# A change to a kernel

A Trainium2 kernel in raw Bass. Each change is traced through the code before it is run; then its result is given, and at the end why.

## The inputs

From the reference program:

~~~python
kernel_name = 'mk_adj_preln_d4_adj_r2_9f3f6d'
~~~

The reference program's inputs, by name, type and shape:

~~~text
x: float32 [8, 1024, 64]
adj: float32 [1024, 1024]
L0_gnn_H: float32 [1024, 64]
L0_gnn_W: float32 [64, 64]
L0_gnn_W_ind: float32 [64, 64]
L0_gnn_a_node: float32 [64]
L0_gnn_a_gn: float32 [64]
L0_gnn_a_ge: float32 [64]
L0_gnn_fcW: float32 [64, 128]
L0_gnn_fcb: float32 [128]
L0_gnn_av: float32 [128]
L1_gnn_W: float32 [64, 64]
L1_gnn_a: float32 [128]
L2_gnn_net_params: float32 [8192]
L3_gnn_Wh: float32 [8, 64, 128]
L3_gnn_bh: float32 [8, 128]
L3_gnn_W_out: float32 [1024, 64]
L3_gnn_b_out: float32 [64]
~~~

## The kernel

This version passes the check below. Parts that the changes do not touch are left out, as marked.

~~~python
from contextlib import ExitStack, contextmanager
import concourse.bass as bass
from concourse import mybir
ALU = mybir.AluOpType
ACT = mybir.ActivationFunctionType
F32 = mybir.dt.float32
F32R = mybir.dt.float32r
BF16 = mybir.dt.bfloat16
AX = mybir.AxisListType.X
P = 128
B, N, F = 8, 1024, 64
NT = N // P
HALF = N // 2
QUARTER = N // 4
HEADS, HID = 8, 128
NEG = -2.0 ** 53
# ... lines 17 to 20 left out
    def __init__(self, eng, sem, base=0):
        self.eng, self.sem, self.base, self.n = eng, sem, base, 0
# ... lines 23 to 28 left out
    before = nc.snapshot_sems()
# ... lines 30 to 34 left out
def layer_norm(nc, m, name, g):
    with ExitStack() as ctx:
# ... lines 37 to 39 left out
        sq = ctx.enter_context(nc.sbuf_tensor(name + "_sq", [P, rows, F], F32))
# ... lines 41 to 49 left out
        cleared = nc.alloc_semaphore(name + "_cleared")
# ... lines 51 to 95 left out
def last_attention(nc, m, w, d, x_saved):
# ... lines 97 to 102 left out
    RING = 4
    with ExitStack() as ctx:
        def sb(n, shape, dt=F32):
            return ctx.enter_context(nc.sbuf_tensor(f"{name}_{n}", shape, dt))
        def sem(n):
            return nc.alloc_semaphore(f"{name}_{n}")
        wh_t, wz, wo, bias, weights_t = w.wh_t, w.wz, w.wo, w.bias, w.weights_t
# ... lines 110 to 116 left out
        row_sum = sb("row_sum", [P, 2, NT])
# ... lines 118 to 144 left out
        weights_loaded = sem("weights_loaded")
# ... lines 146 to 424 left out
        def _(dve):
            def split_rows(n, part):
                dve.wait_ge(x_hi_ready, 2 * n + part + 1)
                cols = slice(part * HALF, (part + 1) * HALF)
# ... lines 429 to 443 left out
            def mask_tile(i):
# ... lines 445 to 448 left out
                if g < HEAD_UNITS:
                    mask, scale = m.mask[:, t, :], m.row_scale[:, t, g // HEADS:g // HEADS + 1]
                else:
                    b = g - HEAD_UNITS
                    dve.wait_ge(mask_built, b * NT + t + 1)
                    mask, scale = masks[:, t % 4, :], row_flag[:, b, t:t + 1]
# ... lines 455 to 508 left out
        def _(act):
            def round_rows(n, part):
                act.wait_ge(x_turned, 2 * n + part + 1)
                act.copy(xs[:, n % 2, part * HALF:(part + 1) * HALF],
                         m.ps_low[:, prep_bank(n, part), :]).then_inc(x_hi_ready, 1)
# ... lines 514 to 545 left out
            def final_activate(g):
# ... lines 547 to 553 left out
                for t in range(NT):
                    cols = slice(t * F, (t + 1) * F)
                    act.activation(hidden[:, cols], m.ps_low[:, 0, cols], ACT.Relu,
                                   scale=inv_high[:, g % 2, t:t + 1])
                    ins = act.activation(share[:, cols], m.ps_low[:, 0, cols], ACT.Identity,
                                         scale=inv_low[:, g % 2, t:t + 1])
# ... lines 560 to 576 left out
            def take_rows(b):
                act.wait_ge(rows_turned, b + 1)
                act.copy(m.h[:, :, b, :].rearrange("p (h c) f -> p h c f", h=2),
                         m.ps_low[:, 1, :].rearrange("p (c h f) -> p h c f", h=2, f=F)).then_inc(rows_back, 1)
# ... lines 581 to 679 left out
def project(nc, m, ctx, name, weight, width, dests):
    turned = ctx.enter_context(nc.sbuf_tensor(name + "_turned", [P, B // 2, N], F32))
# ... lines 682 to 729 left out
        self.nc, self.ctx, self.name, self.clear, self.loads = nc, ctx, name, [], []
# ... lines 731 to 737 left out
        for row, col, src in parts:
# ... lines 739 to 749 left out
    g.member_rows = g.buffer("member_rows", [P, NT, F])
    g.member_cols = g.buffer("member_cols", [P, N])
# ... lines 752 to 774 left out
    g.weights_t = g.buffer("weights_t", [P, 2, N // 32, NT, 32])
# ... lines 776 to 786 left out
def graph_layer(nc, m, g):
    QB = B // 2
    with ExitStack() as ctx:
        def sb(n, shape, dt=F32):
            return ctx.enter_context(nc.sbuf_tensor(f"gl_{n}", shape, dt))
        def sem(n):
            return nc.alloc_semaphore(f"gl_{n}")
        mean, var = sb("mean", [P, QB, NT, 2]), sb("var", [P, QB, NT, 2])
        sq = sb("sq", [P, 2, NT, 2, F])
        turned = sb("turned", [P, 2, N])
# ... lines 797 to 804 left out
        counts = sb("counts", [B, N])
        cleared, weights_loaded = sem("cleared"), sem("weights_loaded")
# ... lines 807 to 810 left out
        projected, rounded, parted = (
            [sem(f"projected{r}") for r in range(2)], [sem(f"rounded{r}") for r in range(2)],
            [sem(f"parted{r}") for r in range(2)])
        mixed, mix_bent = sem("mixed"), sem("mix_bent")
# ... lines 815 to 818 left out
        counted, counts_taken, counts_turned, marked = (
            sem("counted"), sem("counts_taken"), sem("counts_turned"), sem("marked"))
        block = ctx.enter_context(nc.Block())
        def pair(q):
            return slice(2 * q, 2 * q + 2)
        def half(k):
            return slice(k * HALF, (k + 1) * HALF)
        def tiles(k):
            return slice(4 * k, 4 * k + 4)
        def project_bank(r):
            return m.ps_score[:, 1 - r, :].rearrange("p (t c) -> p t c", c=P)
        def mix_bank(q, k):
            return m.ps_low[:, q % 2 * 2 + k, :]
# ... lines 832 to 843 left out
        def _(pe):
# ... lines 845 to 899 left out
            def count(j):
                pe.wait_ge(lives_ready, j + 1)
                for k in range(2):
                    ins = pe.matmul(m.ps_score[0:B, 0, half(k)], lives[:, j, :], m.adj_t[:, j, half(k)],
                                    start=(j == 0), stop=(j == NT - 1))
                if j == NT - 1:
                    ins.then_inc(counted, 1)
# ... lines 907 to 937 left out
        def _(act):
            def square(q):
                act.wait_ge(centred, q + 1)
                act.activation(sq[:, q % 2, :, :, :], m.h[:, :, pair(q), :], ACT.Square).then_inc(squared, 1)
            def root(q):
                act.wait_ge(var_ready, q + 1)
                act.activation(var[:, q, :, :], var[:, q, :, :], ACT.Sqrt).then_inc(std_ready, 1)
            def copy_turned(q):
                act.wait_ge(x_turned, q + 1)
                if q >= 2:
                    act.wait_ge(projected[0], 2 * (q - 1))
                act.copy(turned[:, q % 2, :], m.ps_score[:, 0, :]).then_inc(x_copied, 1)
# ... lines 950 to 997 left out
        def _(dve):
            link = Chain(dve, step)
            def centre(q):
                x, h, mu = m.x[:, :, pair(q), :], m.h[:, :, pair(q), :], mean[:, q, :, :]
                link(dve.tensor_reduce(mu, x, AX, ALU.add))
                link(dve.tensor_scalar(mu, mu, 1.0 / F, None, ALU.mult))
                dve.tensor_tensor(h, x, mu.unsqueeze(3).to_broadcast([P, NT, 2, F]), ALU.subtract)\
                   .then_inc(centred, 1)
            def spread(q):
# ... lines 1007 to 1010 left out
            def finish(q):
                s, h = var[:, q, :, :], m.h[:, :, pair(q), :]
                dve.wait_ge(std_ready, q + 1)
                link(dve.reciprocal(s, s))
                dve.wait_ge(centred, q + 1)
                dve.scalar_tensor_tensor(out=h, in0=h, scalar=0.0,
                                         in1=s.unsqueeze(3).to_broadcast([P, NT, 2, F]),
                                         op0=ALU.max, op1=ALU.mult).then_inc(normed, 1)
# ... lines 1019 to 1109 left out
def graph_attention_layer(nc, m, g):
    name = "gat"
    TILES = B * NT
    Q = 32
    NB = N // Q
    RING = 4
    STRETCH = (0, 6, 12, 18, 25, NB)
    with ExitStack() as ctx:
        def sb(n, shape, dt=F32):
            return ctx.enter_context(nc.sbuf_tensor(f"{name}_{n}", shape, dt))
        def sem(n):
            return nc.alloc_semaphore(f"{name}_{n}")
# ... lines 1122 to 1155 left out
        weights_t = sb("weights_t", [P, 2, NB, NT, Q])
# ... lines 1157 to 1161 left out
        row_sum = sb("row_sum", [P, 2, NT])
# ... lines 1163 to 1234 left out
        def _(pe):
            def add_row(i):
# ... lines 1237 to 1240 left out
                for half in range(2):
                    cols = slice(half * HALF, (half + 1) * HALF)
# ... lines 1243 to 1245 left out
            def open_banks(i):
                if i >= 2:
                    pe.wait_ge(masked_ready, i - 1)
                for half in range(2):
                    cols = slice(half * HALF, (half + 1) * HALF)
# ... lines 1251 to 1299 left out
        def _(dve):
            def mask_tile(i):
                u, t = i // NT, i % NT
                if by_pool(i):
                    dve.wait_ge(bent, i + 1)
                    dve.wait_ge(mask_raised, i + 1 - rowed(i))
                    mask = raised[:, t // 2, :]
                else:
                    dve.wait_ge(scores_ready, rowed(i))
                    mask = m.mask[:, t, :]
# ... lines 1310 to 1351 left out
        def _(act):
# ... lines 1353 to 1381 left out
            act.copy(e2_turned[:], m.ps_low[0:B * NT, 0, 0:P]).then_inc(e2_taken, 1)
# ... lines 1383 to 1385 left out
            act.copy(e2_parts[:], e2_flat[:]).then_inc(e2_hi, 1)
# ... lines 1387 to 1399 left out
        def _(pool):
# ... lines 1401 to 1417 left out
            for u in range(B + 2):
                if 1 <= u < B:
                    for t in range(1, NT, 2):
                        raise_mask(u * NT + t)
                if u >= 2:
# ... lines 1423 to 1462 stand in the diff
            return slice(k * HALF, (k + 1) * HALF)
        def tiles(k):
            return slice(4 * k, 4 * k + 4)
        def project_bank(k, lo, hi):
            return m.ps_low[:, 2 * k:2 * k + 2, :].rearrange("p a (c n) -> p (a c) n", n=2 * P)[:, :, lo:hi]
        def value_part(part, q, k):
# ... lines 1469 to 1489 stand in the diff
                pool.memset(c[:], 0.0).then_inc(cleared, 1)
            pool.memset(m.ident[:], 0.0).then_inc(pool_step, 1)
            pool.wait_ge(pool_step, 1)
            pool.affine_select(out=m.ident[:], in_=m.ident[:], compare_op=ALU.not_equal, fill=1.0,
                               base=0, pattern=[[-1, P]], channel_multiplier=1).then_inc(built, 1)
            pool.memset(an_w[:], 0.0).then_inc(built, 1)
            pool.memset(hyp.upper[:], 1.0).then_inc(pool_step, 1)
# ... lines 1497 to 1500 left out
            pool.wait_ge(weights_loaded, 16 * len(g.loads))
            pool.tensor_scalar(edge_mask[:], g.member_cols[:], 0.0, NEG, ALU.is_le, ALU.mult).then_inc(built, 1)
            pool.tensor_scalar(g.member_rows[:], g.member_rows[:], 0.0, NEG, ALU.is_le, ALU.mult)
            pool.wait_ge(built, 3)
            pool.tensor_scalar(g.member_cols[:], g.member_cols[:], 0.0, None, ALU.is_gt)
            for k in range(2):
# ... lines 1507 to 1559 stand in the diff
                for t in range(NT):
                    ins = pe.transpose(m.ps_score[:, 0, t * P:(t + 1) * P],
                                       scores[:, q % 2, t * P:(t + 1) * P], m.ident[:])
# ... lines 1563 to 1574 stand in the diff
            pe.matmul(m.ps_low[:, 0, 0:F], rows, vecs[:, 0:1].to_broadcast([F, F]), start=True, stop=True)
            pe.matmul(m.ps_low[:, 0, F:F + 1], rows, vecs[:, 1:2], start=True, stop=True)
            pe.matmul(m.ps_low[:, 0, P:P + F], vecs[:, 2:3].to_broadcast([F, P]), m.ident[0:F, 0:F],
                      start=True, stop=True).then_inc(folded, 1)
            pe.wait_ge(placed, 1)
            for q in range(QB):
# ... lines 1581 to 1600 stand in the diff
        def _(act):
            def square(q):
# ... lines 1603 to 1609 stand in the diff
                act.activation(var[:, q, :, :], var[:, q, :, :], ACT.Sqrt).then_inc(std_ready, 1)
# ... lines 1611 to 1628 stand in the diff
                    act.wait_ge(w_turned, q - 1)
                act.copy(scores[:, q % 2, :], m.ps_score[:, 1, :]).then_inc(taken, 1)
            def exp_scores(q):
                act.wait_ge(masked, q + 1)
                act.activation(scores[:, q % 2, :], scores[:, q % 2, :], ACT.Exp, scale=-1.0,
                               bias=neg_max[:, q:q + 1], accum_out=row_sum[:, q:q + 1]).then_inc(exp_ready, 1)
            def copy_weights(q):
                act.wait_ge(w_turned, q + 1)
                if q >= 2:
                    act.wait_ge(summed, q - 1)
# ... lines 1639 to 1664 stand in the diff
            def centre(q):
                x, h, mu = m.x[:, :, pair(q), :], m.h[:, :, pair(q), :], mean[:, q, :, :]
                dve.wait_ge(x_loaded[q], 16)
                link(dve.tensor_reduce(mu, x, AX, ALU.add))
                link(dve.tensor_scalar(mu, mu, 1.0 / F, None, ALU.mult))
                dve.tensor_tensor(h, x, mu.unsqueeze(3).to_broadcast([P, NT, 2, F]), ALU.subtract)\
                   .then_inc(centred, 1)
# ... lines 1672 to 1678 stand in the diff
                dve.wait_ge(std_ready, q + 1)
                link(dve.reciprocal(s, s))
                dve.wait_ge(centred, q + 1)
# ... lines 1682 to 1692 stand in the diff
                link(dve.scalar_tensor_tensor(out=s, in0=s, scalar=0.2, in1=s, op0=ALU.mult, op1=ALU.max))
                if q == 0:
                    dve.wait_ge(built, 3)
                dve.tensor_tensor_reduce(s, s, edge_mask[:], -1.0, HUGE, ALU.add, ALU.min,
                                         neg_max[:, q:q + 1]).then_inc(masked, 1)
            def take_gate(q):
                dve.wait_ge(gated, q + 1)
                dve.tensor_copy(hyp.gate[:, :, pair(q)],
                                m.ps_score[:, 0, 0:2 * NT].rearrange("p (t b) -> p t b", b=2)).then_inc(gate_taken, 1)
            def scale(q):
# ... lines 1703 to 1715 stand in the diff
            dve.wait_ge(built, 2)
            for k in range(2):
                rows = slice(k * F, (k + 1) * F)
# ... lines 1719 to 1743 stand in the diff
    fc_w = g.fc_w[:].rearrange("p (k f) -> p k f", k=2)
    with ExitStack() as part:
        def psb(n, shape, dt=F32):
            return part.enter_context(nc.sbuf_tensor(f"table_{n}", shape, dt))
        def sem(n):
            return nc.alloc_semaphore(f"table_{n}")
        elus = psb("elus", [P, B, F])
        elus_t = psb("elus_t", [F, B, P])
        hidden = psb("hidden", [P, B, P])
        pick_hi = psb("pick_hi", [P, B * F + 18], F32R)
        pick_all = psb("pick_all", [P, B * F + 18])
# ... lines 1755 to 1769 stand in the diff
        rank, members = hyp.rank, g.member_cols
        def mix_bank(t):
# ... lines 1772 to 1800 stand in the diff
                if t >= 2:
                    pe.wait_ge(divided, t - 1)
                for j in range(NT):
                    for part in (hyp.v_hi, hyp.v_lo):
                        ins = pe.matmul(mix_bank(t), m.adj_t[:, j, t * P:(t + 1) * P], part[:, j, :],
                                        start=(j == 0 and part is hyp.v_hi),
                                        stop=(j == NT - 1 and part is hyp.v_lo))
                ins.then_inc(mixed, 1)
            mix(0)
            pe.wait_ge(elued, 1)
# ... lines 1811 to 1821 stand in the diff
                pe.matmul(m.ps_low[:, 2 + half, :], fc_w[0:F, 0, :],
                          elus_t[:, 4 * half:4 * half + 4, :].rearrange("p b e -> p (b e)"),
                          start=True, stop=True).then_inc(hidden_ready, 1)
            mix(2)
            pe.wait_ge(tanh_ready, 2)
            for b in range(B):
# ... lines 1828 to 1852 stand in the diff
            dve.tensor_scalar(neg_all[:], flat, -1.0, None, ALU.mult).then_inc(collected, 1)
            dve.tensor_scalar(pick_all[:, 0:B * F], flat, 1.0, None, ALU.add)
            dve.memset(pick_all[:, B * F + 16:], 1.0)
            link(dve.tensor_tensor(options[:], hyp.edge_rows[:],
                                   hyp.edge_vec[:].unsqueeze(1).to_broadcast([P, B, F]), ALU.mult))
            dve.tensor_reduce(pick_all[:, B * F + B:B * F + 2 * B], options[:], AX, ALU.add)
# ... lines 1859 to 1895 stand in the diff
    with ExitStack() as ctx:
        def sb(n, shape, dt=F32):
            return ctx.enter_context(nc.sbuf_tensor(f"{name}_{n}", shape, dt))
        hyp = Mem()
        hyp.upper = sb("upper", [F, 2, EN])
        hyp.edge_vec = sb("edge_vec", [P, F])
        hyp.edge_rows = sb("edge_rows", [P, B, F])
        hyp.slots = sb("slots", [P, 1])
        hyp.linked = linked = sb("linked", [P, NT])
        hyp.rank = rank = sb("rank", [P, N])
        hyp.slots_int = slots_int = sb("slots_int", [P, 1], mybir.dt.int32)
        hyp.picks = picks = sb("picks", [P, B * F + 18], F32R)
        hyp.picks_neg = picks_neg = sb("picks_neg", [P, B * F], F32R)
        hyp.ident_r = ident_r = sb("ident_r", [P, P], F32R)
        hyp.best = best = sb("best", [P, NT, B])
        hyp.gate = gate = sb("gate", [P, NT, B])
        hyp.neighbours = neighbours = sb("neighbours", [P, NT, B, F])
# ... lines 1913 to 1917 left out
        hyp.v_hi, hyp.v_lo = split(nc, late, name + "_v", [P, NT, B * F])
        hypergraph_edges(nc, m, g, d, hyp)
        hyp.h1_hi, hyp.h1_lo = h1_hi, h1_lo = split(nc, late, name + "_h1", [P, NT, B * F])
        hypergraph_table(nc, m, g, hyp)
        with ExitStack() as part:
            def psb(n, shape, dt=F32):
                return part.enter_context(nc.sbuf_tensor(f"{name}_{n}", shape, dt))
            def sem(n):
                return nc.alloc_semaphore(f"{name}_{n}")
            pick = psb("pick", [P, N], F32R)
            beta = psb("beta", [P, NT, B])
            coef = psb("coef", [P, NT, B])
            diff = m.marks[:].rearrange("p (a n) -> p a n", a=2)
            blend_exp = psb("blend_exp", [P, 2, B * F])
            share = psb("share", [P, 4, B * F])
# ... lines 1933 to 1939 stand in the diff
                sem("beta_asked"), sem("coef_asked"), sem("beta_exped"), sem("coef_exped"))
            diff_ready, blend_ready, blend_exped, share_ready, share_added = (
# ... lines 1942 to 1956 left out
            def _(pe):
                with pe.Fori(0, slot_count(pe)) as k:
# ... lines 1959 to 1963 left out
                    def row_pair(t):
                        pe.wait_ge(rows_taken, k * NT + max(t + 1, 3))
                        row, away = row_banks(t)
                        cols = slice(t * P, (t + 1) * P)
# ... lines 1968 to 1983 left out
            def _(act):
                with act.Fori(0, slot_count(act)) as k:
                    act.wait_ge(beta_asked, k + 1)
                    act.activation(beta[:], beta[:], ACT.Exp, scale=-1.0).then_inc(beta_exped, 1)
# ... lines 1988 to 1991 left out
                        act.activation(blend_exp[:, t % 2, :], row_banks(t)[0], ACT.Exp,
                                       bias=minus_one[:, 0:1]).then_inc(blend_exped, 1)
# ... lines 1994 to 2001 stand in the diff
                    pool.nop().then_inc(coef_seen, 1)
                    pool.tensor_copy(pool_coef[:], coef[:]).then_inc(coef_taken, 1)
                    pool.wait_ge(coef_taken, k + 2)
                    for t in range(NT):
                        pool.wait_ge(share_ready, k * NT + t + 1)
                        s = share[:, t % 4, :]
                        pool.tensor_tensor(by_batch(s), by_batch(s), along(pool_coef, t), ALU.mult)\
                            .then_inc(scaled, 1)
                        pool.wait_ge(scaled, k * NT + t + 1)
# ... lines 2011 to 2013 left out
            def _(dve):
# ... lines 2015 to 2017 left out
                dve.nop().then_inc(rows_taken, 3)
                dve.nop().then_inc(coef_taken, 1)
                steps = 6
                dve.tensor_scalar(pick[:], rank[:], 0.0, None, ALU.is_equal).then_inc(picked, 1)
                dve.wait_ge(picked, 1)
                with dve.Fori(0, slot_count(dve)) as k:
# ... lines 2024 to 2028 left out
                    dve.scalar_tensor_tensor(out=coef[:], in0=coef[:], scalar=0.0,
                                             in1=linked[:].unsqueeze(2).to_broadcast([P, NT, B]),
                                             op0=ALU.min, op1=ALU.mult).then_inc(coef_asked, 1)
# ... lines 2032 to 2034 left out
                    def scale_away(t):
# ... lines 2036 to 2038 left out
                        dve.tensor_tensor(by_batch(diff[:, t % 2, :]), by_batch(row_banks(t)[1]),
                                          along(beta, t), ALU.mult).then_inc(diff_ready, 1)
                    def add_share(t):
# ... lines 2042 to 2048 left out
                        dve.nop().then_inc(rows_taken, 1)
# ... lines 2050 to 2068 left out
def mix_pair(nc, m, name, neighbours, coef_sum, fc_w, fc_b, av):
    with ExitStack() as ctx:
        def sb(n, shape, dt=F32):
            return ctx.enter_context(nc.sbuf_tensor(f"{name}_{n}", shape, dt))
        def sem(n):
            return nc.alloc_semaphore(f"{name}_{n}")
        turned = sb("pair_t", [P, 2, 2, N])
# ... lines 2076 to 2080 left out
        hid, tanhed, parted, scored, exped = (
# ... lines 2082 to 2085 left out
        def _(pe):
# ... lines 2087 to 2107 left out
            for b in range(B):
                q = b // 2
                for s in range(2):
# ... lines 2111 to 2114 left out
                    for half in range(2):
                        cols = slice(half * HALF, (half + 1) * HALF)
# ... lines 2117 to 2137 left out
        def _(dve):
# ... lines 2139 to 2144 left out
            def copy_turned(q, i):
                s, half = i // 2, i % 2
                dve.wait_ge(turned_out, 4 * q + i + 1)
                if q >= 2:
                    dve.wait_ge(hid, 4 * q - 4)
                dve.tensor_copy(turned[:, q % 2, s, half * HALF:(half + 1) * HALF],
                                m.ps_turn[:, half, :]).then_inc(turned_in, 1)
# ... lines 2152 to 2175 left out
def four_layers(nc, d):
    with ExitStack() as ctx:
        m = Mem()
        def sb(n, shape, dt=F32):
            return ctx.enter_context(nc.sbuf_tensor(n, shape, dt))
        m.x = sb("x_sb", [P, NT, B, F])
        m.h = sb("h_sb", [P, NT, B, F])
        m.mask = sb("adj_mask", [P, NT, N], BF16)
        m.deg_inv = sb("deg_inv", [P, NT])
        m.ident = sb("ident", [P, P])
        m.row_scale = sb("row_scale", [P, NT, B])
        m.marks = sb("marks", [P, N])
        m.ps_score = ctx.enter_context(nc.psum_tensor("ps_score", [P, 2, N], F32))
        m.ps_low = ctx.enter_context(nc.psum_tensor("ps_low", [P, 4, HALF], F32))
# ... lines 2190 to 2239 left out
~~~

## The check

Each version is built for the chip and then run in the instruction-level simulator with its race detector on. The run must end, and the outputs must be finite and agree with the reference within bounds. A version can fail by a data race, a semaphore race, a deadlock, NaN or inf, wrong values, a read of memory that it has not written, or a refusal by the build. The simulator fills memory that was never written with NaN and refuses most reads of bytes that still belong to an earlier tile. The race detector takes semaphore waits and drains, with what follows from them, as order. Queue order serves between TensorE's matmuls and transposes, except in the row-tile case below; on another engine it does not order a compute instruction's write after an earlier compute instruction's read, whatever the distance. It also counts as data races, when nothing orders them, two engines on one PSUM bank and 32-partition quadrant, reads included; two matmuls from different row tiles of one tiling mode into one bank and quadrant; and two Pool instructions in which different Q7 cores both read or both write the same 16 partitions, the cores being counted from each operand's start partition. A wait on an engine's compute instruction covers its earlier compute instructions. Most reads of SBUF or PSUM bytes last written under another tensor's name are refused, padding included.

## Change 1, to the kernel above

~~~diff
--- before.py
+++ after.py
@@ -1423,40 +1423,46 @@
                     add_rows(u - 2)
 def hypergraph_edges(nc, m, g, d, hyp):
     QB = B // 2
-    RING = 4
     w, w_t, vecs = g.w, g.w_t, g.vecs
     with ExitStack() as ctx:
         def sb(n, shape, dt=F32):
             return ctx.enter_context(nc.sbuf_tensor(f"edge_{n}", shape, dt))
         def sem(n):
             return nc.alloc_semaphore(f"edge_{n}")
-        adj_ring = hyp.neighbours[:].rearrange("p (r t) b f -> p r (t b f)", r=RING)
+        adj_low = hyp.neighbours[:].rearrange("p (r t) b f -> p r (t b f)", r=NT // 2)
+        adj_high = sb("adj_high", [P, NT // 2, N])
         edge_mask = sb("mask", [P, N])
         an_w = sb("an_w", [P, P])
         sel = sb("sel", [P, 2, P])
         mean, var = sb("mean", [P, QB, NT, 2]), sb("var", [P, QB, NT, 2])
-        sq = [m.marks, sb("sq", [P, N])]
         turned = sb("turned", [P, 2, N])
         scores = sb("scores", [P, 2, N])
         weights_t = sb("weights_t", [P, 2, NT, P])
+        sq = [m.marks[:], weights_t[:, 1, :, :].rearrange("p t e -> p (t e)")]
+        ones = sb("ones", [F, P])
+        counts = sb("counts", [P, NT])
+        total = m.marks
         neg_max, row_sum = sb("neg_max", [P, QB]), sb("row_sum", [P, QB])
         pair_rows = sb("pair_rows", [P, QB, P])
         x_loaded = [sem(f"x_loaded{q}") for q in range(QB)]
         cleared, weights_loaded = sem("cleared"), sem("weights_loaded")
-        adj_loaded = [sem(f"adj_loaded{r}") for r in range(RING)]
+        adj_loaded = [sem(f"adj_loaded{t}") for t in range(NT)]
         pool_step, built = sem("pool_step"), sem("built")
-        adj_masked, adj_turned, adj_copied, adj_summed = (
-            sem("adj_masked"), sem("adj_turned"), sem("adj_copied"), sem("adj_summed"))
+        adj_turned, adj_copied = sem("adj_turned"), sem("adj_copied")
+        counted, filled = sem("counted"), sem("filled")
         step, folded, placed = sem("step"), sem("folded"), sem("placed")
         centred, squared, var_ready, std_ready = (
             sem("centred"), sem("squared"), sem("var_ready"), sem("std_ready"))
         normed, x_turned, x_copied = sem("normed"), sem("x_turned"), sem("x_copied")
         projected, rounded, parted = sem("projected"), sem("rounded"), sem("parted")
+        rows_taken = sem("rows_taken")
         gated, gate_taken = sem("gated"), sem("gate_taken")
         spread, taken, masked, exp_ready = sem("spread"), sem("taken"), sem("masked"), sem("exp_ready")
         w_turned, w_copied, summed, scaled = sem("w_turned"), sem("w_copied"), sem("summed"), sem("scaled")
         doubled = sem("doubled")
         block = ctx.enter_context(nc.Block())
+        def adj(t):
+            return adj_low[:, t, :] if t < NT // 2 else adj_high[:, t - NT // 2, :]
         def pair(q):
             return slice(2 * q, 2 * q + 2)
         def half(k):
@@ -1469,21 +1475,17 @@
             return part[:, tiles(k), q * P:(q + 1) * P]
         @block.sync
         def _(sp):
-            def load_adj(t):
-                if t >= RING:
-                    sp.wait_ge(adj_turned, t - RING + 1)
-                    sp.wait_ge(adj_masked, t - RING + 1)
-                    sp.wait_ge(adj_summed, t - RING + 1)
-                sp.dma_start(adj_ring[:, t % RING, :], d["adj"][t * P:(t + 1) * P, :])\
-                  .then_inc(adj_loaded[t % RING], 16)
-            for q in range(QB):
-                sp.dma_start(m.x[:, :, pair(q), :], d["x"][:, :, pair(q), :]).then_inc(x_loaded[q], 16)
-                if q == 0:
-                    sp.wait_ge(cleared, len(g.clear))
-                    for place, src in g.loads:
-                        sp.dma_start(place, src).then_inc(weights_loaded, 16)
-            for t in range(NT):
-                load_adj(t)
+            sp.dma_start(m.x[:, :, pair(0), :], d["x"][:, :, pair(0), :]).then_inc(x_loaded[0], 16)
+            sp.dma_start(m.x[:, :, pair(1), :], d["x"][:, :, pair(1), :]).then_inc(x_loaded[1], 16)
+            sp.wait_ge(cleared, len(g.clear))
+            for place, src in g.loads:
+                sp.dma_start(place, src).then_inc(weights_loaded, 16)
+            sp.dma_start(adj(0), d["adj"][0:P, :]).then_inc(adj_loaded[0], 16)
+            sp.dma_start(m.x[:, :, pair(2), :], d["x"][:, :, pair(2), :]).then_inc(x_loaded[2], 16)
+            sp.dma_start(adj(1), d["adj"][P:2 * P, :]).then_inc(adj_loaded[1], 16)
+            sp.dma_start(m.x[:, :, pair(3), :], d["x"][:, :, pair(3), :]).then_inc(x_loaded[3], 16)
+            for t in range(2, NT):
+                sp.dma_start(adj(t), d["adj"][t * P:(t + 1) * P, :]).then_inc(adj_loaded[t], 16)
         @block.gpsimd
         def _(pool):
             for c in g.clear:
@@ -1507,53 +1509,52 @@
                 for c in range(2):
                     ins = pool.tensor_copy(sel[:, k, c * F:(c + 1) * F], m.ident[:, k * F:(k + 1) * F])
             ins.then_inc(built, 1)
-            for t in range(NT):
-                pool.wait_ge(adj_loaded[t % RING], 16 * (t // RING + 1))
-                pool.tensor_scalar(m.mask[:, t, :], adj_ring[:, t % RING, :], 0.0, NEG, ALU.is_le, ALU.mult)\
-                    .then_inc(adj_masked, 1)
         @block.tensor
         def _(pe):
             def turn(q):
                 pe.wait_ge(normed, q + 1)
+                if q:
+                    pe.wait_ge(gate_taken, q)
                 if q >= 2:
-                    pe.wait_ge(scaled, q - 1)
-                elif q:
-                    pe.wait_ge(gate_taken, q)
+                    pe.wait_ge(w_copied, q - 1)
                 for t in range(NT):
                     ins = pe.transpose(m.ps_score[:, 0, t * P:(t + 1) * P],
                                        m.h[:, t, pair(q), :].rearrange("p a f -> p (a f)"), m.ident[:])
                 ins.then_inc(x_turned, 1)
             def turn_adj(t):
-                pe.wait_ge(adj_loaded[t % RING], 16 * (t // RING + 1))
+                pe.wait_ge(adj_loaded[t], 16)
                 if t:
                     pe.wait_ge(adj_copied, t)
                 if t % 2:
                     pe.wait_ge(taken, t // 2 + 1)
                 for j in range(NT):
                     ins = pe.transpose(m.ps_score[:, 1, j * P:(j + 1) * P],
-                                       adj_ring[:, t % RING, j * P:(j + 1) * P], m.ident[:])
+                                       adj(t)[:, j * P:(j + 1) * P], m.ident[:])
                 ins.then_inc(adj_turned, 1)
             def project(q):
                 pe.wait_ge(x_copied, q + 1)
                 if q:
                     pe.wait_ge(parted, 2 * q)
+                    pe.wait_ge(rows_taken, 2 * q)
+                if q >= 2:
+                    pe.wait_ge(scaled, q - 1)
                 for t in range(NT):
                     c = t % 2 * 2 * P
                     ins = pe.matmul(m.ps_low[:, t // 2, c:c + 2 * P], turned[:, q % 2, t * P:(t + 1) * P],
                                     w[:, 0:2 * P], start=True, stop=True)
                     if t % 4 == 3:
                         ins.then_inc(projected, 1)
+            def find_gate(q):
+                for t in range(NT):
+                    ins = pe.matmul(m.ps_score[:, 0, 2 * t:2 * t + 2], turned[:, q % 2, t * P:(t + 1) * P],
+                                    w[:, 2 * P:2 * P + 2], start=True, stop=True)
+                ins.then_inc(gated, 1)
             def spread_scores(q):
                 pe.wait_ge(adj_copied, 2 * q + 1)
                 for k in range(2):
                     ins = pe.matmul(m.ps_score[:, 1, half(k)], an_w[:], turned[:, q % 2, half(k)],
                                     start=True, stop=True)
                 ins.then_inc(spread, 1)
-            def find_gate(q):
-                for t in range(NT):
-                    ins = pe.matmul(m.ps_score[:, 0, 2 * t:2 * t + 2], turned[:, q % 2, t * P:(t + 1) * P],
-                                    w[:, 2 * P:2 * P + 2], start=True, stop=True)
-                ins.then_inc(gated, 1)
             def turn_weights(q):
                 pe.wait_ge(exp_ready, q + 1)
                 pe.wait_ge(gate_taken, min(q + 2, QB))
@@ -1563,12 +1564,23 @@
                 ins.then_inc(w_turned, 1)
             def sum_rows(q):
                 pe.wait_ge(w_copied, q + 1)
-                pe.wait_ge(rounded, 2 * q + 2)
+                pe.wait_ge(parted, 2 * min(q + 2, QB))
+                pe.wait_ge(rows_taken, 2 * min(q + 2, QB))
+                if q + 1 == QB:
+                    pe.wait_ge(scaled, q)
                 for t in range(NT):
-                    ins = pe.matmul(m.ps_score[:, 0, 0:P], weights_t[:, q % 2, t, :],
+                    ins = pe.matmul(m.ps_low[:, 3, 0:P], weights_t[:, q % 2, t, :],
                                     m.h[:, t, pair(q), :].rearrange("p a f -> p (a f)"),
                                     start=(t == 0), stop=(t == NT - 1))
                 ins.then_inc(summed, 1)
+            def count():
+                pe.wait_ge(filled, 1)
+                pe.wait_ge(built, 4)
+                pe.wait_ge(adj_copied, NT)
+                for k in range(2):
+                    ins = pe.matmul(m.ps_score[:, 1, half(k)], ones[:], g.member_cols[0:F, half(k)],
+                                    start=True, stop=True)
+                ins.then_inc(counted, 1)
             pe.wait_ge(weights_loaded, 16 * len(g.loads))
             pe.wait_ge(built, 1)
             rows = w_t[:].rearrange("o a f -> o (a f)")
@@ -1581,20 +1593,20 @@
                 turn(q)
                 turn_adj(2 * q)
                 project(q)
+                find_gate(q)
                 spread_scores(q)
-                find_gate(q)
+                if q:
+                    turn_weights(q - 1)
                 turn_adj(2 * q + 1)
                 if q:
-                    turn_weights(q - 1)
                     sum_rows(q - 1)
-            pe.wait_ge(scaled, QB - 1)
+            pe.wait_ge(w_copied, QB - 1)
             turn_weights(QB - 1)
+            count()
             sum_rows(QB - 1)
             pe.wait_ge(scaled, QB)
-            pe.wait_ge(adj_copied, NT)
-            pe.wait_ge(built, 4)
             for k in range(2):
-                ins = pe.matmul(m.ps_score[:, 1, k * HALF:k * HALF + QB * F], sel[:, k, :],
+                ins = pe.matmul(m.ps_low[:, 1 + k, 0:QB * F], sel[:, k, :],
                                 pair_rows[:, :, k * F:(k + 1) * F], start=True, stop=True)
             ins.then_inc(doubled, 1)
         @block.scalar
@@ -1603,7 +1615,7 @@
                 act.wait_ge(centred, q + 1)
                 if q >= 2:
                     act.wait_ge(var_ready, q - 1)
-                act.activation(sq[q % 2][:].rearrange("p (t b f) -> p t b f", b=2, f=F), m.h[:, :, pair(q), :],
+                act.activation(sq[q % 2].rearrange("p (t b f) -> p t b f", b=2, f=F), m.h[:, :, pair(q), :],
                                ACT.Square).then_inc(squared, 1)
             def root(q):
                 act.wait_ge(var_ready, q + 1)
@@ -1611,18 +1623,17 @@
             def copy_turned(q):
                 act.wait_ge(x_turned, q + 1)
                 if q >= 2:
-                    act.wait_ge(gated, q - 1)
+                    act.wait_ge(spread, q - 1)
                 act.copy(turned[:, q % 2, :], m.ps_score[:, 0, :]).then_inc(x_copied, 1)
             def copy_adj(t):
                 act.wait_ge(adj_turned, t + 1)
                 act.copy(m.adj_t[:, :, t * P:(t + 1) * P],
                          m.ps_score[:, 1, :].rearrange("p (j i) -> p j i", j=NT)).then_inc(adj_copied, 1)
-            def take_rows(q):
-                for k in range(2):
-                    act.wait_ge(projected, 2 * q + k + 1)
-                    act.copy(m.h[:, tiles(k), pair(q), :].rearrange("p t b f -> p t (b f)"),
-                             project_bank(k, 0, P))
-                    act.copy(value_part(hyp.v_hi, q, k), project_bank(k, P, 2 * P)).then_inc(rounded, 1)
+            def take_rows(q, k):
+                act.wait_ge(projected, 2 * q + k + 1)
+                act.copy(value_part(hyp.v_hi, q, k), project_bank(k, P, 2 * P)).then_inc(rounded, 1)
+                act.copy(m.h[:, tiles(k), pair(q), :].rearrange("p t b f -> p t (b f)"),
+                         project_bank(k, 0, P)).then_inc(rows_taken, 1)
             def copy_scores(q):
                 act.wait_ge(spread, q + 1)
                 if q >= 2:
@@ -1639,26 +1650,33 @@
                 act.copy(weights_t[:, q % 2, :, :].rearrange("p t e -> p (t e)"), m.ps_score[:, 0, :])\
                    .then_inc(w_copied, 1)
             square(0)
+            square(1)
             root(0)
-            square(1)
-            for q in range(QB):
+            copy_turned(0)
+            root(1)
+            copy_adj(0)
+            take_rows(0, 0)
+            square(2)
+            take_rows(0, 1)
+            root(2)
+            copy_scores(0)
+            square(3)
+            copy_adj(1)
+            root(3)
+            exp_scores(0)
+            for q in range(1, QB):
                 copy_turned(q)
                 copy_adj(2 * q)
-                take_rows(q)
-                if q == 0:
-                    root(1)
+                take_rows(q, 0)
+                take_rows(q, 1)
                 copy_scores(q)
+                copy_weights(q - 1)
                 copy_adj(2 * q + 1)
                 exp_scores(q)
-                if q:
-                    copy_weights(q - 1)
-                if q + 2 < QB:
-                    square(q + 2)
-                    root(q + 2)
             copy_weights(QB - 1)
             act.wait_ge(doubled, 1)
             act.copy(hyp.edge_rows[:].rearrange("p (q k) f -> p k q f", k=2)[:, 0, :, :],
-                     m.ps_score[:, 1, 0:QB * F].rearrange("p (q f) -> p q f", f=F))
+                     m.ps_low[:, 1, 0:QB * F].rearrange("p (q f) -> p q f", f=F))
         @block.vector
         def _(dve):
             link = Chain(dve, step)
@@ -1672,7 +1690,7 @@
             def spread_out(q):
                 s = var[:, q, :, :]
                 dve.wait_ge(squared, q + 1)
-                link(dve.tensor_reduce(s, sq[q % 2][:].rearrange("p (t b f) -> p t b f", b=2, f=F), AX, ALU.add))
+                link(dve.tensor_reduce(s, sq[q % 2].rearrange("p (t b f) -> p t b f", b=2, f=F), AX, ALU.add))
                 dve.tensor_scalar(s, s, 1.0 / F, EPS, ALU.mult, ALU.add).then_inc(var_ready, 1)
             def finish(q):
                 s, h = var[:, q, :, :], m.h[:, :, pair(q), :]
@@ -1682,11 +1700,11 @@
                 dve.scalar_tensor_tensor(out=h, in0=h, scalar=0.0,
                                          in1=s.unsqueeze(3).to_broadcast([P, NT, 2, F]),
                                          op0=ALU.max, op1=ALU.mult).then_inc(normed, 1)
-            def part_values(q):
-                for k in range(2):
-                    dve.wait_ge(rounded, 2 * q + k + 1)
-                    dve.tensor_tensor(value_part(hyp.v_lo, q, k), project_bank(k, P, 2 * P),
-                                      value_part(hyp.v_hi, q, k), ALU.subtract).then_inc(parted, 1)
+            def part_values(q, k):
+                dve.wait_ge(rounded, 2 * q + k + 1)
+                dve.wait_ge(rows_taken, 2 * q + k + 1)
+                dve.tensor_tensor(value_part(hyp.v_lo, q, k), project_bank(k, P, 2 * P),
+                                  value_part(hyp.v_hi, q, k), ALU.subtract).then_inc(parted, 1)
             def mask(q):
                 dve.wait_ge(taken, q + 1)
                 s = scores[:, q % 2, :]
@@ -1703,13 +1721,23 @@
                 dve.wait_ge(exp_ready, q + 1)
                 link(dve.reciprocal(row_sum[:, q:q + 1], row_sum[:, q:q + 1]))
                 dve.wait_ge(summed, q + 1)
-                dve.tensor_scalar(pair_rows[:, q, :], m.ps_score[:, 0, 0:P], row_sum[:, q:q + 1], None,
+                dve.tensor_scalar(pair_rows[:, q, :], m.ps_low[:, 3, 0:P], row_sum[:, q:q + 1], None,
                                   ALU.mult).then_inc(scaled, 1)
-            def sum_adj(t):
-                dve.wait_ge(adj_loaded[t % RING], 16 * (t // RING + 1))
-                dve.tensor_reduce(m.deg_inv[:, t:t + 1], adj_ring[:, t % RING, :], AX, ALU.add)\
-                   .then_inc(adj_summed, 1)
+            def read_adj(t):
+                dve.wait_ge(adj_loaded[t], 16)
+                dve.tensor_scalar(m.mask[:, t, :], adj(t), 0.0, NEG, ALU.is_le, ALU.mult)
+                link(dve.tensor_reduce(m.deg_inv[:, t:t + 1], adj(t), AX, ALU.add))
+            def rank_members():
+                dve.wait_ge(counted, 1)
+                link(dve.tensor_scalar(total[:], m.ps_score[:, 1, :], 0.0, None, ALU.is_equal))
+                link(dve.tensor_tensor(hyp.rank[:], g.member_cols[:], total[:], ALU.max))
+                link(dve.scalar_tensor_tensor(out=total[:], in0=total[:], scalar=float(F),
+                                              in1=m.ps_score[:, 1, :], op0=ALU.mult, op1=ALU.add))
+                link(dve.tensor_reduce(hyp.slots[:], total[:], AX, ALU.max))
+                dve.tensor_copy(hyp.slots_int[:], hyp.slots[:])
+            dve.memset(ones[:], 1.0).then_inc(filled, 1)
             centre(0)
+            centre(1)
             spread_out(0)
             finish(0)
             dve.wait_ge(folded, 1)
@@ -1719,25 +1747,38 @@
                 dve.tensor_copy(an_w[rows, rows], m.ps_low[rows, 0, 0:F])
                 dve.tensor_copy(w[rows, 2 * P + k:2 * P + k + 1], m.ps_low[rows, 0, F:F + 1])
             dve.tensor_copy(hyp.edge_vec[:], m.ps_low[:, 0, P:P + F]).then_inc(placed, 1)
-            centre(1)
             spread_out(1)
+            centre(2)
             finish(1)
-            for q in range(QB):
-                part_values(q)
+            part_values(0, 0)
+            spread_out(2)
+            part_values(0, 1)
+            centre(3)
+            take_gate(0)
+            mask(0)
+            finish(2)
+            spread_out(3)
+            finish(3)
+            read_adj(0)
+            read_adj(1)
+            for q in range(1, QB):
+                read_adj(2 * q)
+                part_values(q, 0)
+                part_values(q, 1)
+                take_gate(q)
                 mask(q)
-                take_gate(q)
-                if q:
-                    scale(q - 1)
-                sum_adj(2 * q)
-                if q + 2 < QB:
-                    centre(q + 2)
-                    spread_out(q + 2)
-                    finish(q + 2)
-                sum_adj(2 * q + 1)
+                read_adj(2 * q + 1)
+                scale(q - 1)
+            link(dve.tensor_scalar(m.deg_inv[:], m.deg_inv[:], 1.0, None, ALU.max))
+            link(dve.reciprocal(m.deg_inv[:], m.deg_inv[:]))
+            dve.wait_ge(built, 4)
+            link(dve.tensor_reduce(counts[:], g.member_rows[:], AX, ALU.max))
+            dve.tensor_scalar(hyp.linked[:], counts[:], 0.0, None, ALU.is_equal)
+            rank_members()
             scale(QB - 1)
             dve.wait_ge(doubled, 1)
             dve.tensor_copy(hyp.edge_rows[:].rearrange("p (q k) f -> p k q f", k=2)[:, 1, :, :],
-                            m.ps_score[:, 1, HALF:HALF + QB * F].rearrange("p (q f) -> p q f", f=F))
+                            m.ps_low[:, 2, 0:QB * F].rearrange("p (q f) -> p q f", f=F))
 def hypergraph_table(nc, m, g, hyp):
     EN = F
     fc_b, av = g.fc_b, g.av
@@ -1755,15 +1796,12 @@
         neg_all = psb("neg_all", [P, B * F])
         neg_hi = psb("neg_hi", [P, B * F], F32R)
         options = psb("options", [P, B, EN])
-        counts = psb("counts", [P, NT])
-        total = m.marks
-        ones = psb("ones", [EN, P])
         step, exped, elued, turned, copied = (
             sem("step"), sem("exped"), sem("elued"), sem("turned"), sem("copied"))
         hidden_ready, tanh_ready, scored, collected, rounded = (
             sem("hidden_ready"), sem("tanh_ready"), sem("scored"), sem("collected"), sem("rounded"))
         h1_rounded = sem("h1_rounded")
-        counted, filled, ranked = sem("counted"), sem("filled"), sem("ranked")
+        ranked, rows_split = sem("ranked"), sem("rows_split")
         mixed, divided = sem("mixed"), sem("divided")
         block = part.enter_context(nc.Block())
         flat = hyp.edge_rows[:].rearrange("p b f -> p (b f)")
@@ -1772,29 +1810,45 @@
             return m.ps_low[:, t % 2, :]
         @block.scalar
         def _(act):
+            def round_rows(t):
+                act.copy(hyp.h1_hi[:, t, :], m.h[:, t, :, :].rearrange("p b f -> p (b f)")).then_inc(h1_rounded, 1)
+            def divide(t):
+                act.wait_ge(mixed, t + 1)
+                act.activation(hyp.neighbours[:, t, :, :].rearrange("p b f -> p (b f)"), mix_bank(t),
+                               ACT.Copy, scale=m.deg_inv[:, t:t + 1]).then_inc(divided, 1)
             act.activation(elus[:], hyp.edge_rows[:], ACT.Exp).then_inc(exped, 1)
             act.copy(hyp.ident_r[:], m.ident[:])
+            round_rows(0)
+            round_rows(1)
+            divide(0)
             act.wait_ge(turned, 1)
             act.copy(elus_t[:, 4:8, :].rearrange("p b e -> p (b e)"), m.ps_score[0:F, 0, HALF:N]).then_inc(copied, 1)
+            act.wait_ge(collected, 1)
+            act.copy(neg_hi[:], neg_all[:]).then_inc(rounded, 1)
+            act.copy(hyp.picks_neg[0:F, :], neg_all[0:F, :])
+            round_rows(2)
+            divide(1)
             for half in range(2):
                 act.wait_ge(hidden_ready, half + 1)
                 act.activation(hidden[:, 4 * half:4 * half + 4, :],
                                m.ps_low[:, 2 + half, :].rearrange("p (b e) -> p b e", b=4),
                                ACT.Tanh, bias=fc_b[:, 0:1]).then_inc(tanh_ready, 1)
-            act.wait_ge(collected, 1)
-            act.copy(neg_hi[:], neg_all[:]).then_inc(rounded, 1)
-            act.copy(hyp.picks_neg[0:F, :], neg_all[0:F, :])
+            for t in range(3, NT):
+                round_rows(t)
+            divide(2)
             act.wait_ge(collected, 2)
             act.copy(pick_hi[:], pick_all[:]).then_inc(rounded, 1)
             act.copy(hyp.picks[0:F, :], pick_all[0:F, :])
-            for t in range(NT):
-                act.copy(hyp.h1_hi[:, t, :], m.h[:, t, :, :].rearrange("p b f -> p (b f)")).then_inc(h1_rounded, 1)
+            for t in range(3, NT):
+                divide(t)
         @block.gpsimd
         def _(pool):
             for t in range(NT):
                 pool.wait_ge(h1_rounded, t + 1)
                 pool.tensor_tensor(hyp.h1_lo[:, t, :], m.h[:, t, :, :].rearrange("p b f -> p (b f)"),
-                                   hyp.h1_hi[:, t, :], ALU.subtract)
+                                   hyp.h1_hi[:, t, :], ALU.subtract).then_inc(rows_split, 1)
+            pool.wait_ge(rows_split, NT)
+            pool.memset(m.h[:], 0.0)
         @block.tensor
         def _(pe):
             def mix(t):
@@ -1811,11 +1865,11 @@
             for b in range(B):
                 ins = pe.transpose(m.ps_score[0:F, 0, b * P:(b + 1) * P], elus[:, b, :], m.ident[:])
             ins.then_inc(turned, 1)
-            pe.wait_ge(filled, 1)
             for half in range(2):
                 cols = slice(half * HALF, (half + 1) * HALF)
-                ins = pe.matmul(m.ps_score[:, 1, cols], ones[:], members[0:EN, cols], start=True, stop=True)
-            ins.then_inc(counted, 1)
+                ins = pe.matmul(m.ps_score[:, 1, cols], hyp.upper[:].rearrange("p a e -> p (a e)"),
+                                rank[0:EN, cols], start=True, stop=True)
+            ins.then_inc(ranked, 1)
             mix(1)
             pe.wait_ge(copied, 2)
             for half in range(2):
@@ -1828,25 +1882,11 @@
                 pe.matmul(m.ps_score[:, 0, b:b + 1], hidden[:, b, :], av[:], start=True, stop=True)
             pe.matmul(m.ps_score[:, 0, HALF:N].rearrange("p (b e) -> p b e", b=B), av[:].to_broadcast([P, P]),
                       hidden[:, :, 0:EN], start=True, stop=True).then_inc(scored, 1)
-            pe.wait_ge(filled, 3)
-            for half in range(2):
-                cols = slice(half * HALF, (half + 1) * HALF)
-                ins = pe.matmul(m.ps_score[:, 1, cols], hyp.upper[:].rearrange("p a e -> p (a e)"),
-                                rank[0:EN, cols], start=True, stop=True)
-            ins.then_inc(ranked, 1)
             for t in range(3, NT):
                 mix(t)
         @block.vector
         def _(dve):
             link = Chain(dve, step)
-            def divide(t):
-                dve.wait_ge(mixed, t + 1)
-                dve.tensor_scalar(hyp.neighbours[:, t, :, :].rearrange("p b f -> p (b f)"), mix_bank(t),
-                                  m.deg_inv[:, t:t + 1], None, ALU.mult).then_inc(divided, 1)
-            link(dve.memset(ones[:], 1.0))
-            dve.nop().then_inc(filled, 1)
-            link(dve.tensor_scalar(m.deg_inv[:], m.deg_inv[:], 1.0, None, ALU.max))
-            link(dve.reciprocal(m.deg_inv[:], m.deg_inv[:]))
             dve.wait_ge(exped, 1)
             link(dve.tensor_scalar(elus[:], elus[:], 1.0, -1.0, ALU.min, ALU.add))
             dve.tensor_tensor(elus[:], elus[:], hyp.edge_rows[:], ALU.max).then_inc(elued, 1)
@@ -1859,37 +1899,22 @@
             dve.wait_ge(turned, 1)
             dve.tensor_copy(elus_t[:, 0:4, :].rearrange("p b e -> p (b e)"), m.ps_score[0:F, 0, 0:HALF])\
                .then_inc(copied, 1)
-            divide(0)
-            dve.wait_ge(counted, 1)
-            link(dve.tensor_scalar(total[:], m.ps_score[:, 1, :], 0.0, None, ALU.is_equal))
-            link(dve.tensor_tensor(rank[:], members[:], total[:], ALU.max))
-            dve.nop().then_inc(filled, 1)
-            link(dve.scalar_tensor_tensor(out=total[:], in0=total[:], scalar=float(EN),
-                                          in1=m.ps_score[:, 1, :], op0=ALU.mult, op1=ALU.add))
-            dve.nop().then_inc(filled, 1)
-            divide(1)
-            link(dve.tensor_reduce(hyp.slots[:], total[:], AX, ALU.max))
-            link(dve.tensor_copy(hyp.slots_int[:], hyp.slots[:]))
-            link(dve.tensor_reduce(counts[:], g.member_rows[:], AX, ALU.max))
-            dve.tensor_scalar(hyp.linked[:], counts[:], 0.0, None, ALU.is_equal)
-            dve.wait_ge(rounded, 1)
-            dve.tensor_tensor(hyp.picks_neg[F:P, :], neg_all[F:P, :], neg_hi[F:P, :], ALU.subtract)
-            divide(2)
-            dve.wait_ge(scored, 1)
-            dve.tensor_copy(pick_all[:, B * F:B * F + B], m.ps_score[:, 0, 0:B]).then_inc(collected, 1)
             dve.wait_ge(ranked, 1)
             link(dve.scalar_tensor_tensor(out=rank[:], in0=m.ps_score[:, 1, :], scalar=1.0,
                                           in1=rank[:], op0=ALU.add, op1=ALU.mult))
-            link(dve.tensor_scalar(rank[:], rank[:], -1.0, None, ALU.add))
-            dve.wait_ge(rounded, 2)
-            dve.tensor_tensor(hyp.picks[F:P, :], pick_all[F:P, :], pick_hi[F:P, :], ALU.subtract)
+            dve.tensor_scalar(rank[:], rank[:], -1.0, None, ALU.add)
+            dve.wait_ge(rounded, 1)
+            dve.tensor_tensor(hyp.picks_neg[F:P, :], neg_all[F:P, :], neg_hi[F:P, :], ALU.subtract)
+            dve.wait_ge(scored, 1)
+            dve.tensor_copy(pick_all[:, B * F:B * F + B], m.ps_score[:, 0, 0:B]).then_inc(collected, 1)
             edge_scores = m.ps_score[:, 0, HALF:N].rearrange("p (b e) -> p b e", b=B)
             for t in range(NT):
                 link(dve.tensor_tensor(options[:], edge_scores,
                                        g.member_rows[:, t, :].unsqueeze(1).to_broadcast([P, B, EN]), ALU.add))
                 link(dve.tensor_reduce(hyp.best[:, t, :], options[:], AX, ALU.max))
-                if t >= 3:
-                    divide(t)
+                if t == 3:
+                    dve.wait_ge(rounded, 2)
+                    dve.tensor_tensor(hyp.picks[F:P, :], pick_all[F:P, :], pick_hi[F:P, :], ALU.subtract)
 def hypergraph_layer(nc, m, g, d):
     name = "hyp"
     EN = F
@@ -1933,7 +1958,6 @@
             pool_coef = psb("pool_coef", [P, NT, B])
             step, picked, small_ready, rows_ready, rows_taken = (
                 sem("stepd"), sem("picked"), sem("small_ready"), sem("rows_ready"), sem("rows_taken"))
-            sums_zeroed = sem("sums_zeroed")
             coef_ready, coef_seen, coef_taken, scaled = (
                 sem("coef_ready"), sem("coef_seen"), sem("coef_taken"), sem("scaled_d"))
             beta_asked, coef_asked, beta_exped, coef_exped = (
@@ -1994,8 +2018,6 @@
             @block.gpsimd
             def _(pool):
                 rows = m.h[:].rearrange("p t b f -> p t (b f)")
-                pool.memset(m.h[:], 0.0).then_inc(sums_zeroed, 1)
-                pool.wait_ge(sums_zeroed, 1)
                 pool.nop().then_inc(share_added, 4)
                 with pool.Fori(0, slot_count(pool)) as k:
                     pool.wait_ge(coef_ready, k + 1)
~~~

### Trace

1. Hunks in order.
   - Buffers: the `adj_ring` slots become eight resident row tiles, `adj_low` (a view of `hyp.neighbours`) and a new `adj_high`. `sq[1]` becomes a view of `weights_t[:, 1]`. `ones`, `counts` and `total` move into the edge block.
   - Sync: DMAs reordered, one semaphore per adjacency tile.
   - Pool: mask building dropped.
   - PE: waits of `turn`, `project` and `sum_rows` altered; row sums go to `ps_low` bank 3; `count()` added; doubled rows go to `ps_low` banks 1 and 2.
   - ACT: `take_rows` split by half; new order.
   - DVE: `read_adj`, `rank_members`; new order.
   - Table: `divide` and `round_rows` on ACT, rank matmul earlier, Pool clears `m.h`.
   - Slot loop: `sums_zeroed` and its memset removed.

2. Space. The edge block holds adj_high 16384, mask 4096, an_w 512, sel 1024, mean and var 512, turned, scores and weights_t 24576, ones 512, counts, neg_max and row_sum about 64, pair_rows 2048: 49728 bytes. The table block, with the h1 pair (32768 if its elements are 4 bytes; `split` is left out) and about 20624 of its own, is larger at 53392. The edge block also ends before `h1_hi` is allocated, so the growth stays below the table's peak.

3. Do the aliases of `sq` collide? `square(1)` and `square(3)` write `weights_t[:, 1]`. `square(3)` waits `var_ready` 2, so `spread_out(1)` has read it. `copy_weights(1)` waits `w_turned` 2, which follows `exp_ready` 2, `masked` 2, and thus DVE's `spread_out(3)`, earlier than `mask(1)`. That chain also orders the two ACT writes. `m.marks` as `total`: the reduce in `spread_out(2)` is linked. The tensor names are unchanged by the views.

4. Adjacency. With r=4 each `adj_low` row is 2·8·64 = 1024 floats; tiles 4 to 7 index `adj_high` 0 to 3. No tile is reused, so no DMA overwrites a read. `turn_adj(t)` and `read_adj(t)` both wait `adj_loaded[t], 16`, each semaphore having one DMA. `m.mask` now comes from a DVE `tensor_scalar` on SBUF, a legal form.

5. `ps_score[:, 0]`.
   - q=0: turn, `x_copied` 1 before project, then `find_gate(0)`.
   - q=1: `turn(1)` waits `gate_taken` 1; `find_gate(1)` follows `x_copied` 2; `turn_weights(0)` waits `gate_taken` 2.
   - q=2: `turn(2)` waits `gate_taken` 2 and `w_copied` 1.
   - Last: `pe.wait_ge(w_copied, QB - 1)` precedes `turn_weights(3)`.
   Every overwrite has its reader awaited.

6. `ps_score[:, 1]`. Even `turn_adj` waits the preceding copy; `spread_scores(q)` waits `adj_copied` 2q+1; odd `turn_adj` waits `taken` q+1. `count` waits `adj_copied` 8, after `turn_adj(7)`, which waited `taken` 4. DVE reads after `counted`, while ACT's last `copy_weights(3)` reads the other half's banks. Clean.

7. `ps_low`. ACT reads a half's banks for `v_hi`, then for `m.h`; DVE waits `rows_taken` for that half, so the two never share a bank. `project(1)` waits `parted` 2 and `rows_taken` 2. `sum_rows(0)` waits both at 4 before writing bank 3; `project(2)` waits `scaled` 1; `project(3)` waits `scaled` 2; `sum_rows(3)` waits 8, 8 and `scaled` 3. The doubled matmuls wait `scaled` 4; ACT then reads bank 1 and DVE bank 2.

8. Is there a cycle in the new orders? First trip: DVE `spread_out(1)` needs `squared` 2, issued before `root(0)`. `part_values(0, 0)` needs `rows_taken` 1; ACT gets there after `root(1)` and `copy_adj(0)`, both fed already. `spread_out(2)` needs `square(2)`, directly behind. `root(2)` needs `var_ready` 3, already passed by DVE. `mask(0)` needs `copy_scores(0)`; then `square(3)` needs `centred` 4, set before `take_gate(0)`. `finish(3)` needs `root(3)`, behind `copy_adj(1)`, for which PE needs `taken` 1. No cycle.

9. Middle trip q=2: ACT copies turned 2 (after `spread` 1), adjacency 4, rows, scores 2, then weights 1. PE issues `spread_scores(2)`, `turn_weights(1)`, `turn_adj(5)`, `sum_rows(1)`. DVE's `take_gate(2)` precedes `mask(2)`, and `scale(1)` follows `sum_rows(1)`. At the end `rank_members` needs only `count`, which stands before `sum_rows(3)`, and that one needs `scaled` 3, done in DVE's q=3 trip. This finishes.

10. `turned[:, q % 2]` is overwritten after `spread` q-1. `spread_scores` now comes after project and `find_gate`, so all three readers are covered. `take_rows` writes `m.h` only after `projected`, hence after the transposes.

11. Rank inputs. `ones[:]` is `[F, P]` against `g.member_cols[0:F, half(k)]`: K=64 at partition 0, 512 columns, one bank. PE waits `filled` 1 and `built` 4; the fourth increment follows Pool's in-place member updates. DVE also waits `built` 4 before reading members. Each PSUM read has a single PSUM operand. The unlinked `slots_int` copy is read in a later block; block ends already had to order DVE's half of `edge_rows` against ACT's first `Exp`.

12. Table progress. `mix(2)` waits `divided` 1: ACT's `divide(0)` comes before its `turned` wait. `divide(1)` needs `mixed` 2, issued before PE waits `copied` 2; both copies need only `turned`. ACT's first `collected` increment is independent of it. `mix(4)` needs `divided` 3, done before ACT waits `collected` 2; `mix(5)` needs `divide(3)`, after it, and `scored` precedes all of `mix(3)` onward. No cycle.

13. Table hazards. DVE changes `rank` only after `ranked`. `options` was last read by an unlinked reduce, but the linked rank operation intervenes and its wait covers it. `picks` waits `rounded` 2. `elus_t` copies are awaited before `ps_score[:, 0]` is rewritten.

14. `divide` operand: `ACT.Copy, scale=m.deg_inv[:, t:t + 1]`. The Trainium skill's ScalarE page lets scale be a per-partition `[128,1]` pointer, applied before the function, and allows a PSUM input. The skill's separate page on ScalarE activation tables states special Copy operand handling for the back end without detail; no stated rule refuses a pointer scale. The value matches the former multiply.

15. `pool.memset(m.h[:], 0.0)`: Pool waited `h1_rounded` 8, hence ACT's reads, and `rows_split` 8, hence its own. No other printed table line reads `m.h`. The slot loop's accumulation begins in a later block. Some slot-loop lines are left out; the old code zeroed at that block's start, so a use of the old `m.h` there would already have met the zeros.

16. Weighing: no fault found in banks, waits, aliases or space. The riskiest new access is `sum_rows` into `ps_low` bank 3 between projections, closed by the `scaled`, `parted` and `rows_taken` waits. The residual doubt is the Copy activation with a pointer scale. The forecast is a pass.

Verdict before the run: it passes the check (chance of passing: 83 in 100).

### Result

The version passed the check. It also gave the right result on a Trainium2 chip.

## Why change 1 passed

A near version failed with a data race:

~~~text
RaceCondition: Single-core race (core 0)
READ(hyp_member_rows) without proper synchronization with prior op WRITE(hyp_member_rows) which is Pool instruction #14, but this READ is only synchronized with Pool instructions through #13.
Prior Instruction I-95 :  PL TensorScalarPtr out=[dt.float32@hyp_member_rows_set:[[512, 128], [1, 512]]] in=[dt.float32@hyp_member_rows_set:[[512, 128], [1, 512]], 0, -9007199254740992] op0=AluOpType.is_le reverse0=False op1=AluOpType.mult reverse1=False apply_transpose=False is_tensor_scalar_addr=False is_scalar_tensor_tensor=False is_tensor_tensor_scan=False negate_second_output=False 
[cut]
~~~

From that version to this one:

~~~diff
--- before.py
+++ after.py
@@ -1607,5 +1607,5 @@
             pe.wait_ge(scaled, QB)
             for k in range(2):
-                ins = pe.matmul(m.ps_low[:, 2, k * QB * F:(k + 1) * QB * F], sel[:, k, :],
+                ins = pe.matmul(m.ps_low[:, 1 + k, 0:QB * F], sel[:, k, :],
                                 pair_rows[:, :, k * F:(k + 1) * F], start=True, stop=True)
             ins.then_inc(doubled, 1)
@@ -1677,5 +1677,5 @@
             act.wait_ge(doubled, 1)
             act.copy(hyp.edge_rows[:].rearrange("p (q k) f -> p k q f", k=2)[:, 0, :, :],
-                     m.ps_low[:, 2, 0:QB * F].rearrange("p (q f) -> p q f", f=F))
+                     m.ps_low[:, 1, 0:QB * F].rearrange("p (q f) -> p q f", f=F))
         @block.vector
         def _(dve):
@@ -1772,4 +1772,5 @@
             link(dve.tensor_scalar(m.deg_inv[:], m.deg_inv[:], 1.0, None, ALU.max))
             link(dve.reciprocal(m.deg_inv[:], m.deg_inv[:]))
+            dve.wait_ge(built, 4)
             link(dve.tensor_reduce(counts[:], g.member_rows[:], AX, ALU.max))
             dve.tensor_scalar(hyp.linked[:], counts[:], 0.0, None, ALU.is_equal)
@@ -1778,5 +1779,5 @@
             dve.wait_ge(doubled, 1)
             dve.tensor_copy(hyp.edge_rows[:].rearrange("p (q k) f -> p k q f", k=2)[:, 1, :, :],
-                            m.ps_low[:, 2, QB * F:2 * QB * F].rearrange("p (q f) -> p q f", f=F))
+                            m.ps_low[:, 2, 0:QB * F].rearrange("p (q f) -> p q f", f=F))
 def hypergraph_table(nc, m, g, hyp):
     EN = F
~~~

The near version broke at DVE's new early read of `g.member_rows`. `link(dve.tensor_reduce(counts[:], g.member_rows[:], AX, ALU.max))` moved into the block in which Pool still rewrites that buffer in place, and Pool's rewrite carries no increment of its own.

The printed increments of `built` come from the `affine_select`, the `an_w` memset, the `edge_mask` operation and, after the member rewrites, the last `sel` copy. Earlier DVE waits reach only 3, in `mask(0)`, which covers Pool up to `edge_mask`. `dve.wait_ge(built, 4)` waits for the `sel` copy, so the rewrite is covered too. The deciding rule is the check's: a wait on an engine's compute instruction covers its earlier compute instructions.

The near version lacks that wait. Its message names a READ of `hyp_member_rows` ordered only through Pool instruction #13, while the rewrite, `is_le` then `mult`, is #14. The printed part of the message stops before the reading instruction; the `counts` reduce is the only printed read of that buffer in the edge block outside Pool. Before the change that reduce stood in the later table block, with the edge block's end in between.

The other lines of that diff close a second fault, which the message does not report. The near version put both halves of the doubled rows into `ps_low` bank 2, where ACT and DVE both read after `doubled` with no order between them. The check counts two engines on one bank and quadrant as a data race, reads included; the passing version gives ACT bank 1 and DVE bank 2.

This version passed the check and gave the right result on the chip. What the near version does on a chip is not run.

The trace in hindsight. The forecast was right. Step 11 decided it: it found that "the fourth increment follows Pool's in-place member updates" and that DVE waits `built` 4. Recounted, `built` reaches 3 at `edge_mask` and 4 at the last `sel` copy. Step 16 ranked `sum_rows` in `ps_low` bank 3 as the riskiest access; the near run points to the member rows, which step 11 had closed.

No step's conclusion is shown false. Step 7 had closed the near version's second fault, with ACT on bank 1 and DVE on bank 2. Step 12 misnames one line: the first `collected` increment is DVE's, on `neg_all`, and ACT waits for it; the absence of a cycle stands. Step 11 rested the order across blocks partly on what block ends "already had to order", an inference. Steps 2 and 15 lean on left-out lines. Step 14 left open the Copy activation with a pointer scale; the build, the check and the chip run accept it here.

To carry over. When a read moves into the block where Pool rewrites its buffer in place without an increment, count the semaphore's increments and check that the reader waits for one on a compute instruction (or a drain) that Pool issued after that rewrite.
